# A change to a kernel

A Trainium2 kernel in Tile. Each change is traced through the code before it is run; then its result is given, and at the end why.

## The inputs

From the reference program:

~~~python
kernel_name = 'mk_adaln_attn_ffn_d1_seqx_r4_d3fd16'
~~~

The reference program's inputs, by name, type and shape:

~~~text
x: float32 [4, 512, 512]
fside_BxSxS_0: float32 [4, 512, 512]
cond_512: float32 [4, 128]
L0_cond_w: float32 [512]
L0_cond_u: float32 [512]
L0_attn_W_qkvz: float32 [12288, 512]
L0_attn_W_ba: float32 [64, 512]
L0_attn_conv_w: float32 [8192, 4]
L0_attn_dt_bias: float32 [32]
L0_attn_A_log: float32 [32]
L0_attn_norm_w: float32 [128]
L0_attn_W_out: float32 [512, 4096]
L0_cond2_w: float32 [512]
L0_cond2_u: float32 [512]
L0_ffn_weight: float32 [512, 512]
L0_ffn_bias: float32 [512]
~~~

## The kernel

This version passes the check below. Parts that the changes do not touch are left out, as marked.

~~~python
from contextlib import ExitStack
import concourse.bass as bass
import concourse.tile as tile
from concourse import mybir
from concourse.masks import make_identity
from concourse._compat import with_exitstack
F32 = mybir.dt.float32
I32 = mybir.dt.int32
AF = mybir.ActivationFunctionType
ALU = mybir.AluOpType
AX = mybir.AxisListType
PSUM = bass.MemoryType.PSUM
P = 128
# ... lines 14 to 20 stand in the diff
    shape[axis] = n
    return ap.to_broadcast(shape)
def backwards(ap):
    (ps, pn), (fs, fn) = ap.ap
    return bass.AP(ap.tensor, ap.offset + fs * (fn - 1), [[ps, pn], [-fs, fn]])
@with_exitstack
def kernel_body(
    ctx: ExitStack,
    tc: tile.TileContext,
    x: bass.AP,
    fside: bass.AP,
    cond: bass.AP,
# ... lines 33 to 46 left out
):
    nc = tc.nc
    B, S, D = x.shape
    HV = A_log.shape[0]
    HQ = HV // 2
    HD = norm_w.shape[0]
    KT = D // P
    NC = S // P
# ... lines 55 to 62 left out
    V, A, G, T, Q = (InOrder(e) for e in (nc.vector, nc.scalar, nc.gpsimd, nc.tensor, nc.sync))
    NB = P // BS
    NM = 2 * NC
    NU = B * HQ
    const = ctx.enter_context(tc.tile_pool(name="const", bufs=1))
    dram = ctx.enter_context(tc.tile_pool(name="dram", bufs=1, space=bass.MemoryType.DRAM))
    pp = ctx.enter_context(tc.tile_pool(name="pp", bufs=1, space=PSUM))
    banks = {"pp": 2, "pj": 3, "inv": 1, "st": 2}
    def bank(tag, name):
        return pp.tile([P, 512], F32, tag=tag, name=name, bufs=banks[tag])
    ident = const.tile([P, P], F32, name="ident")
# ... lines 74 to 90 left out
    for what, op in (("d", ALU.is_gt), ("t", ALU.is_ge)):
# ... lines 92 to 100 left out
    for i in range(2):
        t = const.tile([P, NM, P], F32, name=f"inv_t{i}")
        G.memset(t, 0.0)
        inv_t.append(t)
        t = const.tile([2 * BS, NM, 3 * BS], F32, name=f"inv_n{i}")
        G.memset(t, 0.0)
        inv_n.append(t)
    wu = const.tile([P, 4, KT], F32, name="wu")
    for n, v in enumerate((w1, w2, u1, u2)):
        Q.dma_start(out=wu[:, n, :], in_=v.rearrange("(n p) -> p n", p=P))
    alog = const.tile([P, HV], F32, name="alog")
    Q.dma_start(out=alog, in_=A_log.partition_broadcast(P))
    dtb = const.tile([P, HV], F32, name="dtb")
# ... lines 114 to 140 stand in the diff
    wosc = dram.tile([HQ, 2, P, D], F32, name="wosc")
    NG = (NU + GROUP - 1) // GROUP
    gsc = dram.tile([B, HQ, NC * 2 * P], F32, name="gsc")
    blocks_m = dram.tile([NG, GROUP, NB, NM, BS, BS], F32, name="blocks_m")
    blocks_n = dram.tile([NG, GROUP, NB, NM, BS, BS], F32, name="blocks_n")
    blocks_t = dram.tile([NG, GROUP, NB, NM, BS, BS], F32, name="blocks_t")
# ... lines 147 to 153 stand in the diff
        sp = main.enter_context(tc.tile_pool(name="sp", bufs=1))
        u1p = main.enter_context(tc.tile_pool(name="u1", bufs=1))
        u2p = main.enter_context(tc.tile_pool(name="u2", bufs=2))
        sm = main.enter_context(tc.tile_pool(name="sm", bufs=4))
        xT, cT, beta, gsum, eg = {}, {}, {}, {}, {}
# ... lines 159 to 176 stand in the diff
            d = slice(w["cb"] * P, (w["cb"] + 1) * P)
            Q.dma_start(out=raw, in_=src[w["b"], :, d].rearrange("(c p) d -> p c d", p=P))
            w["raw_" + what] = raw
        def turn_slice(w, what):
            ps = w["ps_" + what] = bank("pj", f"ps_{what}_{w['name']}")
            for c in range(NC):
                T.transpose(ps[:, c * P : (c + 1) * P], w["raw_" + what][:, c, :], ident)
        def wkv_start(n, b, cb, homes=None):
            w = {"n": n, "b": b, "cb": cb, "name": f"{n}_{b}_{cb}"}
            def tile_of(what):
                pool, tag = (homes or {}).get(what, (wkp, what))
                return pool.tile([P, S], F32, tag=tag, name=f"{what}_{w['name']}")
            w["tile"] = tile_of
            if n == 0 and cb == 0:
                xT[b] = bp.tile([P, KT, S], F32, tag="xT", name=f"xT_{b}")
                cT[b] = bp.tile([P, KT, S], F32, tag="cT", name=f"cT_{b}")
            return w
# ... lines 194 to 196 left out
        def wkv_bound(w):
            n, cb, k = w["n"], w["cb"], w["k"]
            w["ek"] = w["tile"]("ek")
            V.tensor_scalar_min(w["ek"], k, 30.0)
            w["d"] = w["tile"]("d")
            V.tensor_scalar(w["d"], k, wu[:, 2 + n, cb : cb + 1], 30.0, ALU.add, ALU.min)
        def wkv_exp(w):
            A.activation(w["ek"], w["ek"], AF.Exp)
            A.activation(w["d"], w["d"], AF.Exp)
        def wkv_x(w):
            if w["n"] == 0:
                b, cb = w["b"], w["cb"]
                A.activation(cT[b][:, cb], w["ps_x"], AF.Exp, scale=-1.0)
                A.copy(xT[b][:, cb], w["ps_x"])
        def wkv_mix(w):
            w["ekv"] = w["tile"]("ekv")
            G.tensor_tensor(w["ekv"], w["ek"], w["k"], ALU.mult)
            G.tensor_tensor(w["d"], w["d"], w["ek"], ALU.subtract)
        def wkv_scan(w, what, back):
            n, b, cb = w["n"], w["b"], w["cb"]
            dec = decay[:, n, cb, b : b + 1].to_broadcast([P, S])
            src = w["ek" if what == "d" else "ekv"]
# ... lines 219 to 244 left out
            V.scalar_tensor_tensor(dst, num, scale[:, b : b + 1], w["df"], ALU.mult, ALU.mult)
            if n == 1:
                Q.dma_start(out=base2[b, cb], in_=num)
        def gates_product(g):
            b = g["b"]
            ps = bank("pj", f"ps_ba_{b}")
            ba = ps[:, : NC * 2 * HV].rearrange("p (c o) -> p c o", c=NC)
            for c in range(NC):
                for k in range(KT):
                    T.matmul(
                        ba[:, c, :], lhsT=cT[b][:, k, c * P : (c + 1) * P],
                        rhs=wbaT[:, k, :], start=(k == 0), stop=(k == KT - 1),
                    )
            g["ba"] = ps[:, : NC * 2 * HV].rearrange("p (c q f r) -> p c q f r", c=NC, f=2, r=2)
# ... lines 259 to 275 left out
        def gates_series(g):
# ... lines 277 to 292 left out
        def gates_sum(g):
            n = NC * HV
            ps = g["ps"] = bank("pj", f"ps_g_{g['b']}")
            flat = g["y"].rearrange("p c h -> p (c h)")
            for i, lhsT in enumerate((tri_le, tri_gt, ones)):
                T.matmul(ps[:, i * n : (i + 1) * n], lhsT=lhsT, rhs=flat, start=True, stop=True)
        def gates_keep(g):
            b, n, ps = g["b"], NC * HV, g["ps"]
            eg[b] = bp.tile([P, 3, NC, HV], F32, tag="eg", name=f"eg_{b}")
            A.activation(eg[b].rearrange("p a c h -> p (a c h)"), ps[:, : 3 * n], AF.Exp)
            gsum[b] = bp.tile([P, 2, NC, HV], F32, tag="gsum", name=f"gsum_{b}")
            sums = gsum[b].rearrange("p s c h -> p s (c h)")
            A.copy(sums[:, 0], ps[:, :n])
            V.tensor_scalar_mul(sums[:, 1], ps[:, :n], -1.0)
            g["flat"] = wkp.tile([P, S], F32, tag="ekv", name=f"sp_f_{b}")
            V.tensor_copy(
                g["flat"][:, :n].rearrange("p (q c r) -> p q c r", q=HQ, c=NC),
                gsum[b][:, 0].rearrange("p c (q r) -> p q c r", r=2),
            )
        def gates_turn(g):
            g["pt"] = bank("pj", f"ps_gt_{g['b']}")
            T.transpose(g["pt"][: NC * HV, :P], g["flat"][:, : NC * HV], ident)
        def gates_rows(g):
            b, n = g["b"], NC * HV
# ... lines 317 to 326 stand in the diff
            u[f"w{r}"] = w
            part = u[f"wpart{r}"] = w[:, :, P:] if r == 5 else w[:, :, :P]
            if b:
                Q.dma_start(out=part, in_=wsc[hq, r].rearrange("p (k o) -> p k o", k=KT))
                return
            raw = u[f"wraw{r}"] = ld.tile([P, D], F32, tag="raw", name=f"wraw_{n}_{r}")
            row = hq * SLAB + r * P
            Q.dma_start(out=raw, in_=W_qkvz[row : row + P, :])
        def slab_turn(n, r):
            b, hq, u = unit(n)
            if b == 0:
                ps = u[f"wps{r}"] = bank("pj", f"ps_w_{n}_{r}")
                for k in range(KT):
                    T.transpose(
                        ps[:, k * P : (k + 1) * P], u[f"wraw{r}"][:, k * P : (k + 1) * P], ident
                    )
        def slab_end(n, r):
            b, hq, u = unit(n)
            if b == 0:
                part = u[f"wpart{r}"]
                A.copy(part, u[f"wps{r}"].rearrange("p (k o) -> p k o", k=KT))
                if B > 1:
                    Q.dma_start(out=wsc[hq, r].rearrange("p (k o) -> p k o", k=KT), in_=part)
        def out_start(n, h):
# ... lines 351 to 355 left out
            raw = u[f"woraw{h}"] = ld.tile([P, KT, P], F32, tag="raw", name=f"woraw_{n}_{h}")
            f = (2 * hq + h) * HD
            Q.dma_start(out=raw, in_=W_out[:, f : f + HD].rearrange("(n p) f -> p n f", p=P))
        def out_turn(n, h):
# ... lines 360 to 364 left out
        def out_end(n, h):
# ... lines 366 to 370 left out
        def project(n, r, half):
            b, hq, u = unit(n)
            if half == 0:
                u[f"pp{r}"] = bank("pp", f"ps_p_{n}_{r}")
            for k in (2 * half, 2 * half + 1):
                T.matmul(
                    u[f"pp{r}"], lhsT=u[f"w{r}"][:, k, :], rhs=cT[b][:, k, :], start=(k == 0),
                    stop=(k == KT - 1),
                )
        def tap(n, r, back):
            b, hq, u = unit(n)
            blk = (hq, HQ + hq, 2 * HQ + 2 * hq, 2 * HQ + 2 * hq + 1)[r]
            ps = u[f"pp{r}"]
            if back == 0:
                u[f"y{r}"] = y = u2p.tile([P, S], F32, tag="y", name=f"y_{n}_{r}")
                A.activation(y, ps, AF.Copy, scale=cw[:, blk, 3:4])
                return
            y = u[f"y{r}"]
            V.scalar_tensor_tensor(
                y[:, back:], ps[:, : S - back], cw[:, blk, 3 - back : 4 - back], y[:, back:],
                ALU.mult, ALU.add,
            )
        def taps(n, r):
            for back in (1, 2, 3):
# ... lines 395 to 401 stand in the diff
            b, hq, u = unit(n)
            sq = u[f"sq{r}"] = u2p.tile([P, S], F32, tag="y", name=f"sq_{n}_{r}")
            A.activation(sq, u[f"x{r}"], AF.Square)
        def norms(n, r):
            b, hq, u = unit(n)
            ps = bank("pj", f"pss_{n}_{r}")
            u[f"pss{r}"] = ps[:, :NC]
            for c in range(NC):
                T.matmul(
                    ps[:, c : c + 1], lhsT=u[f"sq{r}"][:, c * P : (c + 1) * P],
                    rhs=ones[:, 0:1], start=True, stop=True,
                )
        def root_start(v, n, name):
            y = sm.tile([P, n], F32, tag=f"rs_y{n}", name=f"rs_y_{name}")
            t = sm.tile([P, n], F32, tag=f"rs_t{n}", name=f"rs_t_{name}")
            V.tensor_single_scalar(t.bitcast(I32), v.bitcast(I32), 1, ALU.logical_shift_right)
            V.tensor_scalar(
                y.bitcast(I32), t.bitcast(I32), -1.0, float(0x5F3759DF), ALU.mult, ALU.add
            )
            return v, y, t
        def root(v, y, t):
            for _ in range(3):
                G.tensor_tensor(t, y, y, ALU.mult)
                G.tensor_tensor(t, t, v, ALU.mult)
                G.tensor_scalar(t, t, -0.5, 1.5, ALU.mult, ALU.add)
                G.tensor_tensor(y, y, t, ALU.mult)
        def gap_load(n, what):
            b, hq, u = unit(n)
            pool, tag = {"d": (mp, "M"), "t": (u2p, "at")}[what]
            dk = u[what] = pool.tile([P, NM, P], F32, tag=tag, name=f"dk{what}_{n}")
            Q.dma_start(
                out=dk.rearrange("p m t -> p (m t)"), in_=gsc[b, hq].partition_broadcast(P)
            )
        def gap_mask(n, what):
            dk = units[n][what]
            G.tensor_tensor(dk, dk, bc(far[what], 1, NM), ALU.add)
        def gap_exp(n, what, part):
            b, hq, u = unit(n)
            dk = u[what]
            sign = 0 if what == "d" else 1
            for m in range(part * NM // 2, (part + 1) * NM // 2):
                A.activation(
                    dk[:, m, :], dk[:, m, :], AF.Exp, scale=2.0 * sign - 1.0,
                    bias=gsum[b][:, sign, m // 2, 2 * hq + m % 2 : 2 * hq + m % 2 + 1],
                )
        def key_norm(n):
            b, hq, u = unit(n)
# ... lines 449 to 470 stand in the diff
        def key_matrix(n, part):
            b, hq, u = unit(n)
            M = u["d"]
            for c in (2 * part, 2 * part + 1):
                for h in range(2):
                    m = 2 * c + h
                    V.scalar_tensor_tensor(
                        M[:, m, :], u["kk"][:, c, :], u["nbr"][:, c, h : h + 1], M[:, m, :],
                        ALU.mult, ALU.mult,
                    )
        def key_blocks(n):
            M = units[n]["d"]
            g, i = divmod(n, GROUP)
            for d in range(NB):
                at = slice(d * BS, (d + 1) * BS)
                Q.dma_start(
                    out=blocks_m[g, i, d].rearrange("m i j -> i m j"), in_=M[at, :, at]
                )
        ROWS = "u d m i j -> (u d m) (i j)"
        group = {}
        def group_size(g):
            return min(GROUP, NU - g * GROUP) * NB * NM
        def group_load(g):
            size = group_size(g)
            L = group[g] = sp.tile([P, BS, BS], F32, tag="L", name=f"L_{g}")
# ... lines 496 to 512 stand in the diff
            A.copy(Lt[:size], L[:size].rearrange("p i j -> p j i"))
            for there, t in ((blocks_n, L), (blocks_t, Lt)):
                Q.dma_start(
                    out=there[g].rearrange(ROWS)[:size],
                    in_=t[:size].rearrange("p i j -> p (i j)"),
                )
        b0, b1, b2, b3 = (slice(d * BS, (d + 1) * BS) for d in range(NB))
        lo, hi = slice(0, 2 * BS), slice(2 * BS, 4 * BS)
        def inverse_load(n):
# ... lines 522 to 533 left out
        def by_matrix(name):
            return bank("inv", name).rearrange("p (m t) -> p m t", m=NM)
        def inverse_1(n):
            b, hq, u = unit(n)
            M, Tt = u["d"], u["Tt"]
            ps = u["i"] = by_matrix(f"ps_i_{n}")
            for to, up, dn in ((b0, b0, b1), (b1, b2, b3)):
                for m in range(NM):
                    T.matmul(
                        ps[to, m, :BS], lhsT=M[dn, m, up], rhs=Tt[dn, m, dn], start=True, stop=True
# ... lines 544 to 550 stand in the diff
            Tn, nv = u["Tn"], u["nv"]
            ps = u["i"] = by_matrix(f"ps_j_{n}")
            for to, at, col in ((b0, b0, b0), (b2, b1, b2)):
                for m in range(NM):
                    T.matmul(
                        ps[to, m, :BS], lhsT=Tn[at, m, col], rhs=nv[at, m, :], start=True, stop=True
                    )
            for m in range(NM):
                T.matmul(
                    ps[b1, m, :BS], lhsT=nv[b0, m, :], rhs=Tn[b0, m, b0], start=True, stop=True
                )
        def inverse_2_end(n):
# ... lines 563 to 567 left out
        def inverse_3(n):
# ... lines 569 to 575 left out
        def inverse_3_end(n):
# ... lines 577 to 589 left out
        def turn(n, r):
# ... lines 591 to 595 left out
        def turn_end(n, r):
            b, hq, u = unit(n)
            ps = u[f"turn{r}"]
            if r == 1:
                kt = u["kt"] = u1p.tile([P, NC, P], F32, tag="kt", name=f"kt_{n}")
                A.copy(kt.rearrange("p c d -> p (c d)"), ps)
                return
            if r == 2:
                u["vb"] = u2p.tile([P, NC, 2, HD], F32, tag="vb", name=f"vb_{n}")
            for c in range(NC):
                A.activation(
                    u["vb"][:, c, r - 2, :], ps[:, c * P : (c + 1) * P], AF.Copy,
                    scale=u["br"][:, c, r - 2 : r - 1],
# ... lines 609 to 615 stand in the diff
        def queries_end(n, part):
            b, hq, u = unit(n)
            two = u["t"][:, 4 * part : 4 * part + 4].rearrange("p (c h) t -> p c h t", c=2)
            V.tensor_tensor(two, bc(u["kq"][:, 2 * part : 2 * part + 2], 2, 2), two, ALU.mult)
        def query_norm(n):
            b, hq, u = unit(n)
            u["qe"] = sm.tile([P, NC], F32, tag="qe", name=f"qe_{n}")
            V.tensor_scalar(
                u["qe"], u["pss0"], HD * EPS, float(HD) * HD * EPS * EPS, ALU.mult, ALU.add
            )
        def z_product(n, j, half):
# ... lines 627 to 636 left out
        def z_silu(n, j):
            b, hq, u = unit(n)
            if j == 0:
                u["nz"] = u1p.tile([P, NC, 2, HD], F32, tag="nz", name=f"nz_{n}")
# ... lines 641 to 643 left out
        def factor(n, what, c, h):
            b, hq, _ = unit(n)
            return eg[b][:, what, c, 2 * hq + h : 2 * hq + h + 1]
        def chunk_r(n, c):
# ... lines 648 to 660 left out
        def chunk_q_end(n, c):
# ... lines 662 to 676 left out
        def chunk_w_end(n, c):
# ... lines 678 to 686 left out
        def chunk_t(n, c):
# ... lines 688 to 699 left out
        def chunk_t_end(n, c):
# ... lines 701 to 704 left out
            if c < NC - 1:
                new = u2p.tile([P, 2, HD], F32, tag="state", name=f"state_{n}_{c}")
                if c:
                    for h in range(2):
                        V.scalar_tensor_tensor(
                            new[:, h, :], u["state"][:, h, :], factor(n, 2, c, h),
                            u["pst"][:, h, :], ALU.mult, ALU.add,
                        )
                else:
                    V.tensor_copy(new, u["pst"][:, 0:2, :])
                u["state"] = new
            if c:
                V.tensor_tensor(u["o"][:, c], u["po"][:, 0:2, :], u["qs"], ALU.add)
            else:
                V.tensor_copy(u["o"][:, c], u["po"][:, 0:2, :])
# ... lines 720 to 726 stand in the diff
        def out_norm(n):
            b, hq, u = unit(n)
            V.scalar_tensor_tensor(u["ms"], u["ms"], 1.0 / HD, bc(u["qe"], 2, 2), ALU.mult, ALU.add)
            u["oroot"] = root_start(u["ms"].rearrange("p c h -> p (c h)"), 2 * NC, f"o_{n}")
        def out_root(n):
            root(*units[n]["oroot"])
        def out_scale(n, h):
# ... lines 734 to 745 left out
        def head_end(n, h):
            b, hq, u = unit(n)
            if h == 0:
                u["hT"] = u1p.tile([P, 2, S], F32, tag="hT", name=f"hT_{n}")
            A.copy(u["hT"][:, h, :], u["ps_h"])
        def out_product(n, db):
            b, hq, u = unit(n)
            ps = u[f"out{db}"] = bank("pj", f"ps_out_{n}_{db}")
            for h in range(2):
                T.matmul(
                    ps, lhsT=u[f"wo{h}"][:, db * P : (db + 1) * P], rhs=u["hT"][:, h, :],
                    start=(h == 0), stop=(h == 1),
                )
        def out_add(n, db):
            b, hq, u = unit(n)
            V.tensor_tensor(xT[b][:, db], xT[b][:, db], u[f"out{db}"], ALU.add)
            if db == KT - 1:
                if hq == HQ - 1:
                    Q.dma_start(out=x1[b], in_=xT.pop(b))
                del units[n]
# ... lines 766 to 898 stand in the diff
                inverse_load(1)
                for f, *rest in later:
                    f(rest[0], *rest[1:])
    with tc.tile_pool(name="fin", bufs=1) as fin, tc.tile_pool(name="fin2", bufs=2) as fin2:
        bias = fin.tile([1, D], F32, name="bias")
        nc.sync.dma_start(out=bias, in_=ffn_b.unsqueeze(0))
        bwT = fin.tile([P, KT, D], F32, name="bwT")
        for n in range(KT):
            w = fin2.tile([P, D], F32, tag="fw", name=f"fw_{n}")
            nc.sync.dma_start(out=w, in_=ffn_w[n * P : (n + 1) * P, :])
            ab = fin2.tile([P, D], F32, tag="fa", name=f"fa_{n}")
# ... lines 910 to 923 left out
            cb_ = fin2.tile([P, KT, S], F32, tag="cb", name=f"cb_{b}")
# ... lines 925 to 956 left out
    arrays, args = {}, []
# ... lines 958 to 961 left out
    for i, (shape, dtype) in enumerate(_OUTS):
# ... lines 963 to 969 left out
~~~

## The check

Each version is built for the chip and then run in the instruction-level simulator with its race detector on. The run must end, and the outputs must be finite and agree with the reference within bounds. A version can fail by a data race, a semaphore race, a deadlock, NaN or inf, wrong values, a read of memory that it has not written, or a refusal by the build. The simulator fills memory that was never written with NaN and refuses most reads of bytes that still belong to an earlier tile. Tile gives a tile its slot at its first write; tiles of one tag take their slots in the order in which the code first writes them, while other ready work may be reordered; a deadlock over slots is found when the kernel is built.

## Change 1, to the kernel above

~~~diff
--- before.py
+++ after.py
@@ -14,7 +14,7 @@
 EPS = 1e-6
 BS = 32
 GROUP = 4
-AHEAD = 5
+AHEAD = 6
 def bc(ap, axis, n):
     ap = ap.unsqueeze(axis)
     shape = list(ap.shape)
@@ -114,27 +114,6 @@
     Q.dma_start(out=dtb, in_=dt_bias.partition_broadcast(P))
     nw = const.tile([P, 1], F32, name="nw")
     Q.dma_start(out=nw, in_=norm_w.rearrange("(p o) -> p o", o=1))
-    tf = const.tile([P, B], F32, name="tf")
-    with tc.tile_pool(name="tcond", bufs=1) as tp:
-        tcond = tp.tile([P, B, cond.shape[1]], F32, name="tcond")
-        Q.dma_start(out=tcond, in_=cond.partition_broadcast(P))
-        V.tensor_reduce(tf, tcond, AX.X, ALU.add)
-    A.activation(tf, tf, AF.Exp, scale=-1.0)
-    V.tensor_scalar_add(tf, tf, 1.0)
-    V.reciprocal(tf, tf)
-    half_tf = const.tile([P, B], F32, name="half_tf")
-    V.tensor_scalar(half_tf, tf, 0.5, 0.5, ALU.mult, ALU.add)
-    scale = const.tile([P, B], F32, name="scale")
-    V.tensor_scalar(scale, tf, 0.2, 0.8, ALU.mult, ALU.add)
-    ew = const.tile([P, 2, KT], F32, name="ew")
-    A.activation(ew, wu[:, 0:2, :], AF.Exp)
-    A.activation(ew, ew, AF.Exp, scale=-1.0)
-    decay = const.tile([P, 2, KT, B], F32, name="decay")
-    for n in range(2):
-        V.tensor_tensor(decay[:, n], bc(ew[:, n, :], 2, B), bc(half_tf, 1, KT), ALU.mult)
-    nea = const.tile([P, HV], F32, name="nea")
-    A.activation(nea, alog, AF.Exp)
-    V.tensor_scalar_mul(nea, nea, -1.0)
     base2 = dram.tile([B, KT, P, S], F32, name="base2")
     x1 = dram.tile([B, P, KT, S], F32, name="x1")
     wsc = dram.tile([HQ, SLAB // P, P, KT * P], F32, name="wsc")
@@ -147,7 +126,7 @@
     with ExitStack() as main:
         bp = main.enter_context(tc.tile_pool(name="bp", bufs=2))
         wkp = main.enter_context(tc.tile_pool(name="wk", bufs=1))
-        ld = main.enter_context(tc.tile_pool(name="ld", bufs=3))
+        ld = main.enter_context(tc.tile_pool(name="ld", bufs=4))
         wp = main.enter_context(tc.tile_pool(name="wp", bufs=1))
         kp = main.enter_context(tc.tile_pool(name="kp", bufs=AHEAD + 2))
         mp = main.enter_context(tc.tile_pool(name="mp", bufs=AHEAD + 1))
@@ -159,18 +138,40 @@
         units = {}
         def unit(n):
             return (*divmod(n, HQ), units.setdefault(n, {}))
-        wba_raw = ld.tile([2 * HV, D], F32, tag="raw", name="wba_raw")
-        Q.dma_start(out=wba_raw, in_=W_ba)
-        wbaT = wp.tile([P, KT, 2 * HV], F32, name="wbaT")
-        ps = bank("pj", "ps_wba")
-        for k in range(KT):
-            T.transpose(
-                ps[:, k * 2 * HV : (k + 1) * 2 * HV], wba_raw[:, k * P : (k + 1) * P],
-                ident[: 2 * HV, : 2 * HV],
-            )
-        A.copy(wbaT.rearrange("p k o -> p (k o)"), ps[:, : KT * 2 * HV])
-        cw = wp.tile([P, 4 * HQ, 4], F32, name="cw")
-        Q.dma_start(out=cw, in_=conv_w.rearrange("(n p) k -> p n k", p=P))
+        first_raw = {}
+        for cb in range(KT):
+            for what, src in (("k", fside), ("x", x)):
+                if what == "k":
+                    raw = ld.tile([P, NC, P], F32, tag="raw", name=f"raw_k_first_{cb}")
+                else:
+                    pool, tag = (u2p, "y") if cb < 2 else (u1p, "kt" if cb == 2 else "v")
+                    raw = pool.tile([P, NC, P], F32, tag=tag, name=f"raw_x_first_{cb}")
+                A.dma_start(
+                    out=raw,
+                    in_=src[0, :, cb * P : (cb + 1) * P].rearrange("(c p) d -> p c d", p=P),
+                )
+                first_raw[what, cb] = raw
+        tf = const.tile([P, B], F32, name="tf")
+        with tc.tile_pool(name="tcond", bufs=1) as tp:
+            tcond = tp.tile([P, B, cond.shape[1]], F32, name="tcond")
+            Q.dma_start(out=tcond, in_=cond.partition_broadcast(P))
+            V.tensor_reduce(tf, tcond, AX.X, ALU.add)
+        A.activation(tf, tf, AF.Exp, scale=-1.0)
+        V.tensor_scalar_add(tf, tf, 1.0)
+        V.reciprocal(tf, tf)
+        half_tf = const.tile([P, B], F32, name="half_tf")
+        V.tensor_scalar(half_tf, tf, 0.5, 0.5, ALU.mult, ALU.add)
+        scale = const.tile([P, B], F32, name="scale")
+        V.tensor_scalar(scale, tf, 0.2, 0.8, ALU.mult, ALU.add)
+        ew = const.tile([P, 2, KT], F32, name="ew")
+        A.activation(ew, wu[:, 0:2, :], AF.Exp)
+        A.activation(ew, ew, AF.Exp, scale=-1.0)
+        decay = const.tile([P, 2, KT, B], F32, name="decay")
+        for n in range(2):
+            V.tensor_tensor(decay[:, n], bc(ew[:, n, :], 2, B), bc(half_tf, 1, KT), ALU.mult)
+        nea = const.tile([P, HV], F32, name="nea")
+        A.activation(nea, alog, AF.Exp)
+        V.tensor_scalar_mul(nea, nea, -1.0)
         def load_slice(w, what):
             raw = ld.tile([P, NC, P], F32, tag="raw", name=f"raw_{what}_{w['name']}")
             src = {"k": fside, "x": x}[what]
@@ -317,10 +318,12 @@
             rows = wkp.tile([P, S], F32, tag="d", name=f"sp_r_{b}")
             A.copy(rows[:n, :P], g["pt"][:n, :P])
             Q.dma_start(out=gsc[b].rearrange("q (x t) -> (q x) t", t=P), in_=rows[:n, :P])
-        def slab_start(n, r):
-            b, hq, u = unit(n)
-            tag, bufs = {0: ("wx", 3), 1: ("wk", 2), 2: ("wx", 3), 3: ("wx", 3)}.get(r, ("wz", 1))
-            if r == 5:
+        def slab_start(n, r, home=None):
+            b, hq, u = unit(n)
+            tag, bufs = {0: ("wx", 3), 1: ("wk", 1), 2: ("wx", 3), 3: ("wx", 3)}.get(r, ("wz", 1))
+            if home is not None:
+                w = home.rearrange("p (k o) -> p k o", k=KT)
+            elif r == 5:
                 w = u["w4"]
             else:
                 w = wp.tile([P, KT, (2 if r == 4 else 1) * P], F32, tag=tag, bufs=bufs, name=f"w_{n}_{r}")
@@ -395,7 +398,7 @@
                 tap(n, r, back)
         def silu(n, r):
             b, hq, u = unit(n)
-            pool, tag = {0: (u2p, "q"), 1: (kp, "k"), 2: (u2p, "v"), 3: (u2p, "v")}[r]
+            pool, tag = {0: (u2p, "q"), 1: (kp, "k"), 2: (u1p, "v"), 3: (u1p, "v")}[r]
             u[f"x{r}"] = pool.tile([P, S], F32, tag=tag, name=f"{tag}_{n}_{r}")
             A.activation(u[f"x{r}"], u[f"y{r}"], AF.Silu)
         def square(n, r):
@@ -449,22 +452,24 @@
             kn = sm.tile([P, NC], F32, tag="kn", name=f"kn_{n}")
             V.tensor_scalar_add(kn, u["pss1"], HD * EPS)
             u["kroot"] = root_start(kn, NC, f"k_{n}")
+            u["rk"] = u["kroot"][1]
         def key_root(n):
+            root(*units[n]["kroot"])
+            key_factors(n)
+        def key_factors(n):
             b, hq, u = unit(n)
             hs = slice(2 * hq, 2 * hq + 2)
-            root(*u["kroot"])
-            rk = u["kroot"][1]
+            rk = u["rk"]
             br = u["br"] = kp.tile([P, NC, 2], F32, tag="br", name=f"br_{n}")
             G.tensor_tensor(br, beta[b][:, :, hs], bc(rk, 2, 2), ALU.mult)
-            nrk = u["kroot"][2]
-            G.tensor_scalar(nrk, rk, -1.0, None, ALU.mult)
-            nbr = u["nbr"] = sm.tile([P, NC, 2], F32, tag="nbr", name=f"nbr_{n}")
-            G.tensor_tensor(nbr, br, bc(nrk, 2, 2), ALU.mult)
+            nbr = u["nbr"] = kp.tile([P, NC, 2], F32, tag="nbr", name=f"nbr_{n}")
+            G.tensor_tensor(nbr, br, bc(rk, 2, 2), ALU.mult)
+            G.tensor_scalar(nbr, nbr, -1.0, None, ALU.mult)
             nbe = u["nbe"] = kp.tile([P, NC, 2], F32, tag="nbe", name=f"nbe_{n}")
             G.tensor_tensor(nbe, nbr, eg[b][:, 0, :, hs], ALU.mult)
         def key_pairs(n):
             b, hq, u = unit(n)
-            ps = u["kk"] = bank("pj", f"ps_kk_{n}").rearrange("p (c t) -> p c t", t=P)
+            ps = u["kk"] = bank("inv", f"ps_kk_{n}").rearrange("p (c t) -> p c t", t=P)
             for c in range(NC):
                 k = u["x1"][:, c * P : (c + 1) * P]
                 T.matmul(ps[:, c], lhsT=k, rhs=k, start=True, stop=True)
@@ -496,17 +501,17 @@
             Q.dma_start(
                 out=L[:size].rearrange("p i j -> p (i j)"), in_=blocks_m[g].rearrange(ROWS)[:size]
             )
-        def group_step(g, j):
+        def group_step(g, j, E=G):
             size, L = group_size(g), group[g]
             left = BS - 1 - j
             t = sp.tile([P, BS * BS // 4], F32, tag="t", name=f"t_{g}_{j}")
             t = t[:, : left * j].rearrange("p (i j) -> p i j", j=j)
-            G.tensor_tensor(
+            E.tensor_tensor(
                 t[:size], bc(L[:size, j + 1 :, j], 2, j), bc(L[:size, j, :j], 1, left), ALU.mult
             )
-            G.tensor_tensor(L[:size, j + 1 :, :j], L[:size, j + 1 :, :j], t[:size], ALU.add)
+            E.tensor_tensor(L[:size, j + 1 :, :j], L[:size, j + 1 :, :j], t[:size], ALU.add)
             if j == BS - 2:
-                G.memset(L.rearrange("p i j -> p (i j)")[:size, :: BS + 1], 1.0)
+                E.memset(L.rearrange("p i j -> p (i j)")[:size, :: BS + 1], 1.0)
         def group_end(g):
             size, L = group_size(g), group.pop(g)
             Lt = sp.tile([P, BS, BS], F32, tag="Lt", name=f"Lt_{g}")
@@ -544,7 +549,7 @@
                     )
         def inverse_1_end(n):
             b, hq, u = unit(n)
-            u["nv"] = u2p.tile([2 * BS, NM, BS], F32, tag="nv", name=f"nv_{n}")
+            u["nv"] = u1p.tile([2 * BS, NM, BS], F32, tag="nv", name=f"nv_{n}")
             V.tensor_copy(u["nv"], u["i"][lo, :, :BS])
         def inverse_2(n):
             b, hq, u = unit(n)
@@ -609,7 +614,7 @@
                 )
         def queries(n):
             b, hq, u = unit(n)
-            ps = u["kq"] = bank("pj", f"ps_kq_{n}").rearrange("p (c t) -> p c t", t=P)
+            ps = u["kq"] = bank("inv", f"ps_kq_{n}").rearrange("p (c t) -> p c t", t=P)
             for c in range(NC):
                 tok = slice(c * P, (c + 1) * P)
                 T.matmul(ps[:, c], lhsT=u["x1"][:, tok], rhs=u["x0"][:, tok], start=True, stop=True)
@@ -720,7 +725,7 @@
         def chunk_squares(n, c):
             b, hq, u = unit(n)
             for h in range(2):
-                junk = u2p.tile([P, HD], F32, tag="junk", name=f"junk_{n}_{c}_{h}")
+                junk = u1p.tile([P, HD], F32, tag="junk", name=f"junk_{n}_{c}_{h}")
                 A.activation(
                     junk, u["o"][:, c, h, :], AF.Square, accum_out=u["ms"][:, c, h : h + 1]
                 )
@@ -766,133 +771,249 @@
         K, F, C, O, W = AHEAD, 0, -1, -2, -3
         plan = [
             [(chunk_w, C, 0), (out_product, W, 0), (z_silu, O, 1), (chunk_w_end, C, 0),
-             (queries_end, C, 1), (gap_mask, K, "d"), (out_norm, O), (out_root, O), ("load",),
-             ("wkv", load_slice, "k")],
+             (gap_mask, K, "d"), (out_norm, O), (out_root, O), ("load",)],
             [(out_product, W, 1), ("gate", gates_product), (gap_exp, K, "d", 0), (out_add, W, 0),
              (gap_mask, F, "t"), (slab_start, F, 2)],
             [(chunk_t, C, 0), (inverse_1, F), ("wkv", turn_slice, "k"), (out_add, W, 1),
-             (chunk_t_end, C, 0), ("gate", gates_exp), (gap_exp, K, "d", 1), ("sub", 1, 2)],
+             (chunk_t_end, C, 0), ("gate", gates_exp), (gap_exp, K, "d", 1), ("sub", 1, 21)],
             [(slab_turn, K, 1), (out_product, W, 2), (out_product, W, 3), ("wkv", wkv_copy),
              (inverse_1_end, F), (out_scale, O, 0), (gap_exp, F, "t", 0), (chunk_squares, C, 0),
-             ("gate", gates_series), ("sub", 3, 4), ("wkv", load_slice, "x")],
-            [(chunk_r, C, 1), (inverse_2, F), ("gate", gates_sum), (out_add, W, 2),
+             ("gate", gates_series), ("wkv", load_slice, "x"), ("sub", 2, 22)],
+            [(chunk_r, C, 1), (inverse_2, F), (out_add, W, 2),
              (chunk_r_end, C, 1), (out_add, W, 3), (slab_end, K, 1), (chunk_q_end, C, 1),
-             (gap_exp, F, "t", 1), ("sub", 5, 6)],
+             (gap_exp, F, "t", 1), ("sub", 3, 23)],
             [(project, K, 1, 0), (head_turn, O, 0), (slab_turn, F, 2), ("wkv", turn_slice, "x"),
-             ("gate", gates_keep), (inverse_2_end, F), (out_scale, O, 1), ("wkv", wkv_bound),
-             ("sub", 7, 8)],
-            [(chunk_w, C, 1), (project, K, 1, 1), ("gate", gates_turn), (chunk_w_end, C, 1),
-             (head_end, O, 0), (slab_end, F, 2), ("wkv", wkv_exp), ("wkv", wkv_x), ("sub", 9, 10),
-             (slab_start, F, 3)],
+             (inverse_2_end, F), (out_scale, O, 1), ("wkv", wkv_bound), ("sub", 4, 24)],
+            [(chunk_w, C, 1), (project, K, 1, 1), ("gate", gates_sum), (chunk_w_end, C, 1),
+             (head_end, O, 0), (slab_end, F, 2), ("wkv", wkv_exp), ("wkv", wkv_x),
+             (slab_start, F, 3), ("sub", 5, 25)],
             [(project, F, 2, 0), (head_turn, O, 1), (tap, K, 1, 0), (taps, K, 1),
-             ("gate", gates_rows), ("wkv", wkv_mix), ("sub", 11, 12)],
-            [(chunk_t, C, 1), (inverse_3, F), (chunk_t_end, C, 1), (head_end, O, 1), (silu, K, 1),
-             ("wkv", wkv_scan, "d", False), ("sub", 13, 14), (slab_start, F, 0)],
-            [(project, F, 2, 1), (slab_turn, F, 3), (inverse_3_end, F), ("wkv", wkv_scan, "d", True),
-             (square, K, 1), (chunk_squares, C, 1), ("sub", 15, 16)],
+             ("gate", gates_keep), ("wkv", wkv_mix), ("sub", 6, 26)],
+            [(chunk_t, C, 1), (inverse_3, F), ("gate", gates_turn), (chunk_t_end, C, 1), (head_end, O, 1), (silu, K, 1),
+             ("wkv", wkv_scan, "d", False), (slab_start, F, 0), ("sub", 7, 27)],
+            [(project, F, 2, 1), (slab_turn, F, 3), ("gate", gates_rows), (inverse_3_end, F), ("wkv", wkv_scan, "d", True),
+             (square, K, 1), (chunk_squares, C, 1), ("sub", 8, 28)],
             [(chunk_r, C, 2), (inverse_4, F), (tap, F, 2, 0), (slab_end, F, 3), (tap, F, 2, 1),
              (chunk_r_end, C, 2), (tap, F, 2, 2), (tap, F, 2, 3), (chunk_q_end, C, 2),
-             ("wkv", wkv_sum, "d"), ("sub", 17, 18), (slab_start, C, 4), (slab_start, C, 5)],
+             ("wkv", wkv_sum, "d"), (slab_start, C, 4), (slab_start, C, 5), ("sub", 9, 29)],
             [(project, F, 3, 0), (norms, K, 1), (slab_turn, F, 0), (inverse_4_end, F), (silu, F, 2),
-             ("wkv", wkv_scan, "n", False), ("sub", 19, 20)],
+             ("wkv", wkv_scan, "n", False), ("sub", 10, 30)],
             [(chunk_w, C, 2), (project, F, 3, 1), (chunk_w_end, C, 2), (key_norm, K), (key_root, K),
-             (slab_end, F, 0), ("wkv", wkv_scan, "n", True), ("sub", 21, 22)],
-            [(project, F, 0, 0), (turn, F, 2), (tap, F, 3, 0), (taps, F, 3), ("wkv", wkv_sum, "n"),
-             ("sub", 23, 24), (out_start, O, 0)],
+             (slab_end, F, 0), ("wkv", wkv_scan, "n", True), ("sub", 11, None)],
+            [(project, F, 0, 0), (turn, F, 2), (tap, F, 3, 0), (taps, F, 3), ("store",), ("wkv", wkv_sum, "n"), (out_start, O, 0), ("sub", 12, None)],
             [(chunk_t, C, 2), (slab_turn, C, 4), (chunk_t_end, C, 2), (silu, F, 3),
-             (turn_end, F, 2), ("wkv", wkv_under), ("sub", 25, 26)],
+             (turn_end, F, 2), ("soon", load_slice, "k"), ("wkv", wkv_under), ("sub", 13, None)],
             [(project, F, 0, 1), (turn, F, 1), (slab_turn, C, 5), (slab_end, C, 4),
-             (chunk_squares, C, 2), ("wkv", wkv_over), ("sub", 27, 28), (out_start, O, 1)],
+             (chunk_squares, C, 2), ("wkv", wkv_over), (out_start, O, 1), ("sub", 14, None)],
             [(chunk_r, C, 3), (key_pairs, K), (tap, F, 0, 0), (slab_end, C, 5), (turn_end, F, 1),
              (tap, F, 0, 1), (chunk_r_end, C, 3), (tap, F, 0, 2), (tap, F, 0, 3),
-             (chunk_q_end, C, 3), ("sub", 29, 30)],
-            [(z_product, C, 0, 0), (turn, F, 3), (key_matrix, K, 0), (silu, F, 0)],
+             (chunk_q_end, C, 3), ("sub", 15, None)],
+            [(z_product, C, 0, 0), (turn, F, 3), (key_matrix, K, 0), (silu, F, 0), ("sub", 16, None)],
             [(chunk_w, C, 3), (z_product, C, 0, 1), (out_turn, O, 0), (chunk_w_end, C, 3),
-             (turn_end, F, 3), (square, F, 0), (key_matrix, K, 1), ("wkv", wkv_end), ("store",),
-             (gap_load, K + 1, "d"), (slab_start, K + 1, 1)],
-            [(z_product, C, 1, 0), (out_turn, O, 1), (out_end, O, 0), (key_blocks, K)],
+             (turn_end, F, 3), (square, F, 0), (key_matrix, K, 1), ("wkv", wkv_end),
+             (gap_load, K + 1, "d"), (slab_start, K + 1, 1), ("sub", 17, None)],
+            [(z_product, C, 1, 0), (out_turn, O, 1), (out_end, O, 0), (key_blocks, K), ("sub", 18, None)],
             [(chunk_t, C, 3), (norms, F, 0), (queries, F), (z_silu, C, 0), (out_end, O, 1),
-             (inverse_load, F + 1)],
-            [(z_product, C, 1, 1), (chunk_t_end, C, 3), (query_norm, F), (queries_end, F, 0),
-             (chunk_squares, C, 3), (gap_load, F + 1, "t")],
+             (inverse_load, F + 1), ("sub", 19, None)],
+            [(z_product, C, 1, 1), (chunk_t_end, C, 3), (query_norm, F), (queries_end, F, 0), (queries_end, F, 1),
+             (chunk_squares, C, 3), (gap_load, F + 1, "t"), ("sub", 20, None)],
         ]
         INVERSE = (
             inverse_1, inverse_1_end, inverse_2, inverse_2_end, inverse_3, inverse_3_end,
             inverse_4, inverse_4_end,
         )
         EXTRA = {
-            2: (0, 0), 4: (0, 1), 5: (0, 2), 6: (0, 3), 9: (1, 0), 10: (1, 1), 12: (1, 2), 13: (1, 3),
+            3: (0, 0), 4: (0, 1), 5: (0, 2), 7: (0, 3), 9: (1, 0), 11: (1, 1), 12: (1, 2), 13: (1, 3),
         }
         GATES = 8
-        spread = {
-            "k": (u2p, "q"), "ekv": (u2p, "q"), "ek": (u2p, "v"), "d": (u2p, "v"), "f": (u2p, "y"),
-            "b": (u1p, "kt"),
-        }
-        stages = [s[1:] for line in plan for s in line if s[0] == "wkv"]
+        lent = []
+        for pool, tag, count, shape in (
+            (mp, "M", AHEAD + 1, [P, NM, P]), (u2p, "at", 2, [P, NM, P]),
+            (u2p, "o", 2, [P, NC, 2, HD]), (u2p, "vb", 2, [P, NC, 2, HD]),
+        ):
+            for i in range(count):
+                t = pool.tile(shape, F32, tag=tag, name=f"lent_{tag}_{i}")
+                flat = t.rearrange("p m t -> p (m t)" if len(shape) == 3 else "p c h d -> p (c h d)")
+                lent += [flat[:, :S], flat[:, S : 2 * S]]
+        for tag in ("f", "b"):
+            lent.append(wkp.tile([P, S], F32, tag=tag, name=f"lent_{tag}"))
+        lent.reverse()
+        homes = []
+        for pool, tag, shape in ((u1p, "nz", [P, NC, 2, HD]), (u1p, "hT", [P, 2, S])):
+            t = pool.tile(shape, F32, tag=tag, name=f"lent_{tag}")
+            flat = t.rearrange("p a s -> p (a s)" if len(shape) == 3 else "p c h d -> p (c h d)")
+            homes += [flat[:, :S], flat[:, S : 2 * S]]
+        for i in range(2):
+            homes.append(u2p.tile([P, S], F32, tag="q", name=f"lent_q_{i}"))
+        def first_turn(w):
+            for what, tag in (("k", "pj"), ("x", "pp")):
+                ps = w["ps_" + what] = bank(tag, f"ps_{what}_first_{w['cb']}")
+                for c in range(NC):
+                    T.transpose(
+                        ps[:, c * P : (c + 1) * P], first_raw[what, w["cb"]][:, c, :], ident
+                    )
+        def first_bound(w):
+            cb, ps = w["cb"], w["ps_k"]
+            for what in ("k", "ek", "d", "ekv", "df", "db", "nb"):
+                w[what] = lent.pop()
+            w["nf"] = w["ek"]
+            V.tensor_scalar_min(w["ek"], ps, 30.0)
+            V.tensor_scalar(w["d"], ps, wu[:, 2, cb : cb + 1], 30.0, ALU.add, ALU.min)
+            A.copy(w["k"], ps)
+        def first_scan(w, what):
+            dec = decay[:, 0, w["cb"], 0:1].to_broadcast([P, S])
+            src = w["ek" if what == "d" else "ekv"]
+            V.tensor_tensor_scan(w[what + "f"], dec, src, 0.0, ALU.mult, ALU.add)
+            V.tensor_tensor_scan(
+                backwards(w[what + "b"]), dec, backwards(src), 0.0, ALU.mult, ALU.add
+            )
+        def first_mix(w):
+            G.tensor_tensor(w["ekv"], w["ek"], w["k"], ALU.mult)
+            G.tensor_tensor(w["d"], w["d"], w["ek"], ALU.subtract)
+            G.tensor_tensor(w["k"], w["d"], w["k"], ALU.mult)
+        def first_sum(w, what):
+            ps = w["sum_" + what] = bank("st", f"ps_{what}_first_{w['cb']}")
+            parts = (w["d" if what == "d" else "k"], w[what + "f"], w[what + "b"])
+            for i, part in enumerate(parts):
+                T.matmul(ps, lhsT=ident, rhs=part, start=(i == 0), stop=(i == 2))
+        def first_end(w):
+            cb, den = w["cb"], w["df"]
+            V.tensor_scalar_max(den, w["sum_d"], 1e-8)
+            e = cT[0][:, cb]
+            V.scalar_tensor_tensor(den, e, 1.0, den, ALU.add, ALU.mult)
+            V.reciprocal(den, den)
+            V.scalar_tensor_tensor(e, w["sum_n"], scale[:, 0:1], den, ALU.mult, ALU.mult)
         work = []
+        stages = (
+            first_turn, first_bound, wkv_exp, wkv_x, first_mix, (first_scan, "d"), (first_sum, "d"),
+            (first_scan, "n"), (first_sum, "n"), first_end,
+        )
         for cb in range(KT):
-            w = wkv_start(0, 0, cb, spread if cb % 2 else None)
-            for i, (f, *args) in enumerate(stages):
-                work.append((i + cb * len(stages) // 2, cb, f, w, args))
-        for _, _, f, w, args in sorted(work, key=lambda s: s[:2]):
+            w = wkv_start(0, 0, cb)
+            for i, f in enumerate(stages):
+                work.append((i + 4 * cb, cb, f, w))
+        turned = 0
+        for i, (_, cb, f, w) in enumerate(sorted(work, key=lambda s: s[:2])):
+            f, *args = f if isinstance(f, tuple) else (f,)
             f(w, *args)
+            if i % 6 == 5 and turned < AHEAD:
+                if turned == 0:
+                    for n in range(AHEAD):
+                        if n < 2:
+                            slab_start(n, 1, homes[n])
+                if turned + 2 < AHEAD:
+                    slab_start(turned + 2, 1, homes[turned + 2])
+                slab_turn(turned, 1)
+                slab_end(turned, 1)
+                turned += 1
+        for n in range(turned, AHEAD):
+            slab_turn(n, 1)
+            slab_end(n, 1)
+        wba_raw = ld.tile([2 * HV, D], F32, tag="raw", name="wba_raw")
+        Q.dma_start(out=wba_raw, in_=W_ba)
+        wbaT = wp.tile([P, KT, 2 * HV], F32, name="wbaT")
+        ps = bank("pj", "ps_wba")
+        for k in range(KT):
+            T.transpose(
+                ps[:, k * 2 * HV : (k + 1) * 2 * HV], wba_raw[:, k * P : (k + 1) * P],
+                ident[: 2 * HV, : 2 * HV],
+            )
+        A.copy(wbaT.rearrange("p k o -> p (k o)"), ps[:, : KT * 2 * HV])
+        cw = wp.tile([P, 4 * HQ, 4], F32, name="cw")
+        Q.dma_start(out=cw, in_=conv_w.rearrange("(n p) k -> p n k", p=P))
         g = {"b": 0}
-        for line in plan:
-            for s in line:
-                if s[0] == "gate":
-                    s[1](g)
-        early = [
-            (f, *args) for shift in (K + 1, K) for line in plan for f, *rest in line
-            if not isinstance(f, str) and rest[0] == shift for args in (rest[1:],)
-        ]
-        work = [
-            (i + 5 * n, n, f, args) for n in range(AHEAD) for i, (f, *args) in enumerate(early)
-        ]
-        for _, n, f, args in sorted(work, key=lambda s: s[:2]):
-            f(n, *args)
-        for f, *args in early:
-            if f in (gap_load, slab_start, gap_mask):
-                f(AHEAD, *args)
+        def first_key(n):
+            project(n, 1, 0)
+            project(n, 1, 1)
+        def first_conv(n):
+            tap(n, 1, 0)
+            taps(n, 1)
+        kn = kp.tile([P, AHEAD * NC], F32, tag="kn", bufs=1, name="kn_first")
+        def first_norm(n):
+            silu(n, 1)
+            square(n, 1)
+            norms(n, 1)
+            V.tensor_scalar_add(kn[:, n * NC : (n + 1) * NC], units[n]["pss1"], HD * EPS)
+        gates_product(g)
+        first_key(0)
+        gates_exp(g)
+        first_key(1)
+        first_conv(0)
+        gates_series(g)
+        gates_sum(g)
+        first_key(2)
+        first_conv(1)
+        gates_keep(g)
+        gates_turn(g)
+        gates_rows(g)
+        for n in range(AHEAD + 1):
+            gap_load(n, "d")
         gap_load(0, "t")
-        gap_mask(0, "t")
-        group_load(0)
-        for j in range(1, BS - 1):
-            group_step(0, j)
+        slab_start(AHEAD, 1)
+        first_norm(0)
+        for n in range(2, AHEAD):
+            first_conv(n)
+            if n + 1 < AHEAD:
+                first_key(n + 1)
+            first_norm(n - 1)
+        first_norm(AHEAD - 1)
+        many = root_start(kn, AHEAD * NC, "first")
+        root(*many)
+        for n in range(AHEAD):
+            units[n]["rk"] = many[1][:, n * NC : (n + 1) * NC]
+            key_factors(n)
+            gap_mask(n, "d")
+            gap_exp(n, "d", 0)
+            gap_exp(n, "d", 1)
+            key_pairs(n)
+            key_matrix(n, 0)
+            key_matrix(n, 1)
+            key_blocks(n)
+            if n == GROUP - 1:
+                group_load(0)
+        extras = {}
+        def extra(i):
+            b, hq = divmod(i, HQ)
+            if i not in extras and hq in EXTRA and i < NU:
+                n, cb = EXTRA[hq]
+                if b + (n == 0) < B:
+                    extras[i] = wkv_start(n, b + (n == 0), cb)
+            return extras.get(i)
         for i in range(NU - W):
             b, hq = divmod(i, HQ)
-            w = g = None
-            if hq in EXTRA and i < NU:
-                n, cb = EXTRA[hq]
-                if b + (n == 0) < B:
-                    w = wkv_start(n, b + (n == 0), cb)
-            if hq == GATES and b + 1 < B:
-                g = {"b": b + 1}
-            s = i + 1 if i else -1
-            s = s // GROUP if s > 0 and s % GROUP == 0 and s < NU else None
+            w, soon = extra(i), extra(i + 1)
+            g = {"b": b + 1} if hq == GATES and b + 1 < B else None
+            s, half = (i + 2) // GROUP, (i + 2) % GROUP
+            s = s if s and half < 2 and s * GROUP < NU else None
             later = []
-            for line in plan:
+            for slot, line in enumerate(plan):
                 for f, *rest in line:
                     if f == "wkv":
                         if w:
                             rest[0](w, *rest[1:])
+                    elif f == "soon":
+                        if soon:
+                            rest[0](soon, *rest[1:])
                     elif f == "gate":
                         if g:
                             rest[0](g)
                     elif f == "load":
-                        if s is not None:
+                        if s is not None and half == 0:
                             group_load(s)
                     elif f == "sub":
-                        if s is not None:
-                            for j in rest:
-                                group_step(s, j)
+                        if s is not None and rest[half] is not None:
+                            group_step(s, rest[half])
                     elif f == "store":
-                        if s is not None:
+                        if s is not None and half == 1:
                             group_end(s)
                     elif 0 <= i + rest[0] < NU:
                         if i == 0 and (f in INVERSE or f == gap_load and rest[0] > K):
                             later.append((f, *rest))
-                        elif i or f not in (gap_mask, inverse_load):
+                        elif i or f != inverse_load:
                             f(i + rest[0], *rest[1:])
+                if i == 0 and slot == 16:
+                    for j in range(1, BS - 1):
+                        group_step(0, j, V)
             if i == 0:
                 group_end(0)
                 inverse_load(0)
~~~

### Trace

1. The hunks in diff order.
 - AHEAD goes from 5 to 6, so `kp` has 8 bufs and `mp` has 7.
 - The cond block (tf, scale, decay, nea) moves inside `main`.
 - `ld` goes from 3 to 4. wba and cw load later. Eight `first_raw` tiles are loaded from A into tags raw, y, kt, v.
 - `slab_start` gains `home`, and tag wk drops to 1 buf.
 - v, nv and junk move to `u1p`.
 - `key_factors` is split out and nbr moves to `kp`.
 - kk and kq move to bank tag `inv` (1 buf).
 - `group_step` takes an engine.
 - The plan is reordered and group steps spread over two units. EXTRA changes.
 - A new prologue uses `lent` and `homes`. `soon` and `extra` are added, and group 0 steps run on V.

2. Sizes: `x T` tiles and banks give S=512, NC=4, KT=4, NM=8, NB=4. EXTRA reaches 13 and GATES is 8. HQ=16 is taken as the example, so HV=32. `ps[:, :NC*2*HV]` is 256 columns and 3n is 384, each within 512.

3. `lent`: M gives 7 tiles, at, o and vb 2 each, so 26 halves, plus f and b makes 28. `first_bound` pops 7 names for 4 values of cb, also 28. cb 0 takes M0, M1, M2 and M3's first half. cb 1 ends at M6. cb 3 ends with f and b. Is a half read before it is written? ek, d and k are written in `first_bound`, ekv in `first_mix`, df and db in scan d, nf and nb in scan n. nf is ek, overwritten at stage 7, after mix (4) and scan d (5) have read it. Every read has its writer.

4. Values of the first pass. d becomes exp(k+u)-exp(k). `first_sum` adds d, df and db, so the token counted twice by the two scans is corrected. For n, `w["k"]` becomes d*k, formed after ekv has read k. `first_end` multiplies den by (1+e^-x), takes the reciprocal, then overwrites cT with num*scale*den. Each V instruction there has at most one PSUM input, as the Trainium skill's PSUM page requires. `wkv_end` uses the same scale and df form; the left-out lines cannot be compared line for line.

5. PSUM in the first pass. Stage keys are i+4cb. cb 1 turns at key 4, when cb 0's `wkv_x` (key 3) has read ps_x, so `pp` with 2 holds. `st`: cb 0 sums at 6 and 8 and ends at 9; cb 1 sums at 10. The slab turns use `pj` and `slab_end` releases each one at once.

6. Slab interleave. The list has 40 items; i%6==5 hits 5, 11, 17, 23, 29, 35, six turns for AHEAD=6. At i=5, slabs 0, 1 and 2 start, then `slab_turn(0)`. Raw slots: raw_k 0 and 1 are released by turns of key 0 and 4, which precede. Can raw for slab 2 block? It needs another slot; slab 0's is freed by `slab_turn(0,1)`, which waits only on slab 0's DMA, earlier on Q. No T instruction before that needs the later DMA, so no cycle. homes holds 2+2+2=6 entries of 512 floats, matching `rearrange("p (k o)")`. `if n < 2` starts 0 and 1; turned+2 covers 2 to 5.

7. Key prologue. `pp`: key0, key1, conv0, key2, conv1, then conv n, key n+1; never more than two live. Tag y: y_0 and y_1 fill both slots. `first_norm(0)` reads y_0 by silu, then sq_0 takes its slot; conv2's y takes sq_0's after norms(0). For n=5: conv5, norm4, norm5, with the same rotation. kn is 6*4=24 columns, all written before `root_start`. `many[1]` is y, which `root` updates in place. nbr = -(beta*rk*rk), as before. GpSimd operands are all SBUF.

8. M ring. `gap_load(n,"d")` for 0..6 fills 7 slots after the lent tiles' last readers. `gap_load(7)` is deferred at i=0 to `later`, behind inverse_4 of unit 0. `gap_mask(6,"d")` and `gap_mask(0,"t")` now run in the plan at i=0 because only `inverse_load` is skipped. No mask is doubled or missing. `kp` with 8 spans units i-1 to i+6.

9. Does `inv` with one buf deadlock? inverse_4 is line 10 and its end line 11. key_pairs is at 16, read at 17 and 18. queries is at 20, read twice by `queries_end` at 21. Next comes inverse_1 in the next trip's line 2. At i=0 the inverses come after queries. V reaches key_matrix without needing T work that waits for `inv`, as far as the printed users show. The banks of `turn`, `z_product` and the chunk matmuls are left out.

10. Group steps. (i+2) divmod 4: i=2 gives s=1 half 0, steps 1 to 20 in lines 2 to 21. i=3 gives half 1, steps 21 to 30 in lines 2 to 11, store at line 13. `key_blocks(7)` ran at i=1, before `group_load(1)`. `inverse_load(4)` is i=3 line 20, after the store. Group 0: loaded after unit 3's blocks, steps 1..30 on V at slot 16 of i=0, `group_end(0)` at the trip's end. L is free by i=2. All match.

11. Single buffers. v: silu 2 at line 11, turn 2 at 13, silu 3 at 14, turn 3 at 17. wk: w_6_1 is last read by project at line 6, next started at 18. nv: written once per unit; later readers are in inverse_2 and perhaps the left-out stages of the same unit, before the next inverse_1_end. junk is only scratch.

12. Extras and gates. EXTRA 3, 4, 5, 7 finish cT[1] in unit 7; gates run at 8 with rows at line 9. `gap_load` for unit 16 is at i=9 line 18. Extra 9 is apart from gates at 8, so the wkp tags ekv and d do not collide. `soon` loads raw k one trip early. Counting raw at lines 14, 15 and 18 gives three live, below 4. xT[0] is released at i=18, before a third batch's first write at i=19. gates_turn at line 8 finds ps_g released by gates_keep at line 7.

13. Space. The larger growth is k 2 KiB, M 4 KiB, raw 2 KiB, and shrinkage wk 2, v 2, nv 1, junk 0.5 KiB. Net of these is about 2.5 KiB, plus some small tiles and tcond, which now sits above the main pools. The total cannot be formed from the printed lines.

14. Weighing. The riskiest new access is the reuse of M, nz, hT and q as prologue storage. It closes because each lent half is written in `first_bound`, the scans or `slab_end`, and last read before the slot is taken again. The single `inv` bank closes on printed order. What remains open is space and the unseen bank users. The forecast is a pass.

Verdict before the run: it passes the check (chance of passing: 76 in 100).

### Result

The version passed the check. It also gave the right result on a Trainium2 chip.

## Why change 1 passed

A near version deadlocked:

~~~text
DeadlockException: Deadlock detected!
Tile wba_raw_183 (needed by I-184, InstDMACopy from kernel.py::62) is waiting for a slot of tag 'raw' of pool 'ld' (bufs=4); all of that tag's slots are held by raw_k_first_0_143, raw_k_first_1_147, raw_k_first_2_151, raw_k_first_3_155.
If the tiles on a line above must be live at the same time, raise bufs= for their tag or give some of them another tag.
  line 1086, in kernel: with _tile.TileContext(nc) as tc:
~~~

From that version to this one (the hunks that bear on the fault; 2 others are left out):

~~~diff
--- before.py
+++ after.py
@@ -173,16 +173,4 @@
         A.activation(nea, alog, AF.Exp)
         V.tensor_scalar_mul(nea, nea, -1.0)
-        wba_raw = ld.tile([2 * HV, D], F32, tag="raw", name="wba_raw")
-        Q.dma_start(out=wba_raw, in_=W_ba)
-        wbaT = wp.tile([P, KT, 2 * HV], F32, name="wbaT")
-        ps = bank("pj", "ps_wba")
-        for k in range(KT):
-            T.transpose(
-                ps[:, k * 2 * HV : (k + 1) * 2 * HV], wba_raw[:, k * P : (k + 1) * P],
-                ident[: 2 * HV, : 2 * HV],
-            )
-        A.copy(wbaT.rearrange("p k o -> p (k o)"), ps[:, : KT * 2 * HV])
-        cw = wp.tile([P, 4 * HQ, 4], F32, name="cw")
-        Q.dma_start(out=cw, in_=conv_w.rearrange("(n p) k -> p n k", p=P))
         def load_slice(w, what):
             raw = ld.tile([P, NC, P], F32, tag="raw", name=f"raw_{what}_{w['name']}")
@@ -922,4 +910,16 @@
             slab_turn(n, 1)
             slab_end(n, 1)
+        wba_raw = ld.tile([2 * HV, D], F32, tag="raw", name="wba_raw")
+        Q.dma_start(out=wba_raw, in_=W_ba)
+        wbaT = wp.tile([P, KT, 2 * HV], F32, name="wbaT")
+        ps = bank("pj", "ps_wba")
+        for k in range(KT):
+            T.transpose(
+                ps[:, k * 2 * HV : (k + 1) * 2 * HV], wba_raw[:, k * P : (k + 1) * P],
+                ident[: 2 * HV, : 2 * HV],
+            )
+        A.copy(wbaT.rearrange("p k o -> p (k o)"), ps[:, : KT * 2 * HV])
+        cw = wp.tile([P, 4 * HQ, 4], F32, name="cw")
+        Q.dma_start(out=cw, in_=conv_w.rearrange("(n p) k -> p n k", p=P))
         g = {"b": 0}
         def first_key(n):
~~~

The `raw` tag of `ld` has 4 slots, and the four tiles `raw_k_first_0` to `raw_k_first_3` fill it. Each slot is freed only by the transposes of `first_turn`, which go through the in-order wrapper `T`.

In the near version `wba_raw` stood after those four loads but before `first_turn`. Its DMA needed a fifth slot. The `ps_wba` transposes needed `wba_raw`, and `first_turn` was written behind them on `T`, so no slot could be freed. The message names this tile, this tag and the four holders. The part through `T` is read from the code.

Here the line `wba_raw = ld.tile([2 * HV, D], F32, tag="raw", name="wba_raw")` comes after the loop `for n in range(turned, AHEAD):`. By then every `first_turn` and every `slab_turn` of the prologue has been written, and each waits on earlier loads. `wbaT` and `cw` move with it and are still written before `gates_product(g)` and the first `tap`.

Before change 1, `wba_raw` came before any `load_slice` or slab load in the printed order, so no such holder stood ahead of it.

The rule comes from the message and the code: when all of a tag's slots are held, a further tile whose reader is queued, on an in-order engine, ahead of the readers that free those slots can never get a slot.

The trace in hindsight. One clause is incomplete: step 14 says that each lent half is written in `first_bound`, the scans or `slab_end`, but `ekv` is first written in `first_mix`, as step 3 says. This does not touch the verdict. The nearest to the deciding point is step 6, which runs the `raw` slots for the slabs: at item 5 `first_turn` has run for cb 0 and 1, two slots are free, and `slab_turn(0, 1)` frees the third slab's. It does not place `wba_raw`, which only step 1 mentions ("wba and cw load later"), so the riskiest wait went unexamined.

Step 2 takes HQ=16 as an example. Steps 4, 9 and 11 lean partly on left-out lines. Step 13 leaves the space total open; the pass settles that, and settles that the single `inv` bank builds without deadlock. The chip's right result is a separate run that agrees.

To carry over. When a prologue fills every slot of a tag with preloaded tiles, check each later tile of that tag: a slot for it must be freed by instructions that do not stand, on an in-order engine, behind the instructions that read the new tile.
